# A change to a kernel

A Trainium2 kernel in raw Bass. Each change is traced through the code before it is run; then its result is given, and at the end why.

## The inputs

From the reference program:

~~~python
kernel_name = 'mk_hybrid_d2_jaxref_r8_632e92'
~~~

The reference program's inputs, by name, type and shape:

~~~text
L0_attn_a_X: float32 [2, 1024, 256]
L0_attn_a_Wq: float32 [256, 512]
L0_attn_a_Wk: float32 [256, 256]
L0_attn_a_Wv: float32 [256, 256]
L0_attn_a_Wo: float32 [512, 256]
L0_attn_b_Wq: float32 [256, 256]
L0_attn_b_Wk: float32 [256, 64]
L0_attn_b_Wv: float32 [256, 64]
L0_attn_b_Wproj: float32 [256, 256]
L0_ffn_W1: float32 [512, 256]
L0_ffn_b1: float32 [512]
L0_ffn_W2: float32 [512, 512]
L0_ffn_b2: float32 [512]
L0_ffn_W3: float32 [256, 512]
L0_ffn_b3: float32 [256]
L1_attn_a_Wq: float32 [256, 512]
L1_attn_a_Wk: float32 [256, 128]
L1_attn_a_Wv: float32 [256, 64]
L1_attn_a_Wo: float32 [256, 256]
L1_attn_a_lq1: float32 [16, 16]
L1_attn_a_lq2: float32 [16, 16]
L1_attn_a_lk1: float32 [16, 16]
L1_attn_a_lk2: float32 [16, 16]
L1_attn_a_rms_w: float32 [16]
L1_attn_b_Wq: float32 [256, 256]
L1_attn_b_Wk: float32 [256, 256]
L1_attn_b_Wv: float32 [256, 256]
L1_attn_b_Wo: float32 [256, 256]
L1_attn_b_Wbeta: float32 [256, 16]
L1_attn_b_ln_w: float32 [16, 16]
L1_attn_b_ln_b: float32 [16, 16]
L1_attn_b_Wg1: float32 [256, 16]
L1_attn_b_Wg2: float32 [16, 256]
L1_attn_b_norm_w: float32 [256]
L1_ffn_gate_W_packed: int32 [2048, 128]
L1_ffn_gate_scales: float32 [2048, 8]
L1_ffn_up_W_packed: int32 [2048, 128]
L1_ffn_up_scales: float32 [2048, 8]
L1_ffn_down_W_packed: int32 [256, 1024]
L1_ffn_down_scales: float32 [256, 64]
~~~

## The kernel

This version passes the check below. Parts that the changes do not touch are left out, as marked.

~~~python
from contextlib import ExitStack
import concourse.bass as bass
import numpy as np
from concourse import mybir
F32 = mybir.dt.float32
BF16 = mybir.dt.bfloat16
I32 = mybir.dt.int32
ALU = mybir.AluOpType
ACT = mybir.ActivationFunctionType
AX = mybir.AxisListType
ds = bass.ds
P = 128
B, T, C = 2, 1024, 256
TOK = B * T
TILES = TOK // P
BT = T // P
KC = C // P
QB = 512
# ... lines 19 to 22 left out
    def sem(self, name):
        s = self.nc.alloc_semaphore(name=f"{self.tag}_{name}")
        self.sems.append(s)
        return s
    def sb(self, name, shape, dt=F32):
        return self.stack.enter_context(self.nc.sbuf_tensor(f"{self.tag}_{name}", shape, dt))
# ... lines 29 to 33 left out
    ph = Phase(nc, "init")
# ... lines 35 to 61 left out
def norm_transpose(nc, m, tag, interleave=False, loads=None):
    ph = Phase(nc, tag)
# ... lines 64 to 74 left out
    with nc.Block() as block:
# ... lines 76 to 80 left out
        def _(dve):
# ... lines 82 to 87 left out
            def scale(q):
# ... lines 89 to 91 left out
                dve.scalar_tensor_tensor(shift[:, quarter(q)], mv[:, quarter(q), 0], -1.0, rstd[:, quarter(q)],
                                         ALU.mult, ALU.mult).then_inc(shifted, 1)
                for t in (4 * q, 4 * q + 1):
                    dve.tensor_scalar(xn[:, t, :], m.x[:, t, :], mv[:, t, 0:1], rstd[:, t:t + 1],
                                      ALU.subtract, ALU.mult).then_inc(scaled_d, 1)
# ... lines 97 to 123 left out
        def _(pe):
            for q in range(NQ):
                for c in range(KC):
                    for t in range(4):
# ... lines 128 to 131 left out
                        src = xn[:, 4 * q + t, c::2] if interleave else xn[:, 4 * q + t, c * P:(c + 1) * P]
                        last = pe.transpose(m.ps[:, 2 * q + c, t * P:(t + 1) * P], src, m.ident[:])
                    last.then_inc(turned, 1)
    ph.close()
def project_rope(nc, m, tag, w_d, tiles, wv_d, kv, hd, vpad, cos_d, sin_d, scr, v_sb):
    ph = Phase(nc, tag)
# ... lines 138 to 159 left out
    with nc.Block() as block:
# ... lines 161 to 188 left out
        def _(dve):
            def rotate(n):
# ... lines 191 to 193 left out
                dve.tensor_tensor(tc[:, a, :], m.ps[:, 2 * a, :], cos[:, at:at + QB], ALU.mult).then_inc(turned, 1)
                dve.tensor_tensor(ts[:, a, :], m.ps[:, 2 * a + 1, :], sin[:, at:at + QB], ALU.mult).then_inc(turned, 1)
# ... lines 196 to 201 left out
            def remainder(n):
# ... lines 203 to 207 left out
                dve.tensor_tensor(rest[:, a, :], r[:, a, :], parts[:, n % PB, 0, :], ALU.subtract).then_inc(low1, 1)
# ... lines 209 to 218 left out
        def _(pool):
            for n in range(len(items)):
                a = n % 2
                pool.wait_ge(mid, n + 1)
                pool.tensor_tensor(parts[:, n % PB, 2, :], rest[:, a, :], parts[:, n % PB, 1, :],
                                   ALU.subtract).then_inc(low2, 1)
# ... lines 225 to 249 left out
HG = 4
GB = 16 // HG
def pipelined(e, ops, per, iters, lead=8):
    def slot(i, s, end):
        for lag, fn in ops:
            if 0 <= s - lag < end:
                fn(i, s - lag)
    assert max(lag for lag, _ in ops) < lead <= per
    for s in range(lead):
        slot(0, s, per)
    with e.Fori(0, iters - 1) as i:
        for s in range(lead, per + lead):
            slot(i, s, per + lead)
    for s in range(lead, per + max(lag for lag, _ in ops)):
        slot(iters - 1, s, per)
def wait(e, sem, i, each, k):
    if isinstance(i, int):
        if i * each + k > 0:
            e.wait_ge(sem, i * each + k)
    else:
        assert k > 0
        e.wait_ge(sem, i * each + k)
def keep_warm(pe, m, bank, count):
    for _ in range(count):
        pe.matmul(m.ps[:, bank, :], m.ident_b[:], m.warm[:], start=True, stop=True)
def attention(nc, m, tag, scr, v_sb, wo_d, hd, kv_in_group, q_rows, scale, softcap):
    ph = Phase(nc, tag)
# ... lines 277 to 285 left out
    v_st = ph.sb("v_st", [P, 2, BT, kv_in_group, 32])
    e = ph.sb("e", [P, ER, HG, QB])
    y = ph.sb("y", [P, QB])
    rz = ph.sb("rz", [P, QB])
    y_raw = ph.sb("y_raw", [P, QB])
    if plain:
        q_row = ph.sb("q_row", [rows, 2, HG, T], BF16)
        k_row = ph.sb("k_row", [rows, 2, T], BF16)
        nm = ph.sb("nm", [P, 2, HG, BT])
        nm_two = ph.sb("nm_two", [P, HG, 2, 4])
        nmT = ph.sb("nmT", [HG * BT, P])
        nmp = ph.sb("nmp", [HG * BT, 3, P], BF16)
# ... lines 298 to 306 left out
    exped, masked, weighed = ph.sem("exped"), ph.sem("masked"), ph.sem("weighed")
# ... lines 308 to 312 left out
    NS, NQ = len(steps), T // QB
    PER, ITERS = 2 * NS, B * GB // 2
# ... lines 315 to 318 left out
    ROW_BANKS = (3, 5, 6)
    n4 = lambda u, k: 4 * u + k
    lo_of = lambda qb, kt: max(kt * P - qb * QB, 0)
    def place(u):
        g, s = u // NS, u % NS
        return g, g % 2, s, *steps[s], lo_of(*steps[s])
# ... lines 325 to 330 left out
    with nc.Block() as block:
        @block.sync
        def _(sp):
            sp.dma_start(wo[:], wo_d.rearrange("(j p) n -> p j n", p=P)).then_inc(wo_loaded, 16)
            def stage(g):
# ... lines 336 to 346 left out
                sp.dma_start(v_st[:, par, :, :, :], v_sb[:, b * BT:(b + 1) * BT,
# ... lines 348 to 372 left out
        def _(pe):
            pe.wait_ge(ones_set, 3 if plain else 1)
            pe.wait_ge(wo_loaded, 16)
            def row_piece(k):
                def run(i, u):
                    g, par, s, *_ = place(u)
                    n = 4 * s + k
                    h, t, key, keys, c = piece(n)
                    if n == 0:
                        pe.wait_ge(row_staged[par], i * (12 * 16) + (g // 2 + 1) * 12 * 16)
                    bank = ROW_BANKS[n4(u, k) % 3]
                    wait(pe, row_max, i, 4 * PER, n4(u, k) - 2)
                    last = pe.matmul(m.ps[:, bank, 0:keys], q_row[:, par, h, t * P:(t + 1) * P],
                                     k_row[:, par, key:key + keys], start=True, stop=True)
                    if c != 0:
                        last = pe.matmul(m.ps[:, bank, keys - P:keys], m.ident_b[:], m.later_k[:],
                                         start=False, stop=True, skip_group_check=True)
                    last.then_inc(row_scores, 1)
                return run
            def turn_maxima(i, u):
                g, par, s, *_ = place(u)
                if s == NS - 1:
                    wait(pe, max_step, i, 2 * SPLIT, g * SPLIT + 1)
                    wait(pe, o_added, i, 4 * NQ, 2 * (g - 1) * NQ + 2)
                    pe.transpose(m.ps[0:HG * BT, 7, 0:P], nm[:, par].rearrange("p h t -> p (h t)"), m.ident[:]).then_inc(max_turned, 1)
            def scores(p):
                def run(i, u):
                    g, par, s, qb, kt, lo = place(u)
                    if s == 0 and p == 0:
                        pe.wait_ge(staged[par], i * (16 * N_DMA) + (g // 2 + 1) * 16 * N_DMA)
                        if plain:
                            pe.wait_ge(max_staged, i * 96 + (g + 1) * 48)
                    if not plain:
                        wait(pe, s_read[p], i, PER, u)
                    for h in (2 * p, 2 * p + 1):
                        bank = n4(u, h) % 3 if plain else h
                        if plain:
                            wait(pe, s_read[0], i, 4 * PER, n4(u, h) - 2)
                        for st in range(stacks):
                            last = pe.matmul(m.ps[:, bank, lo:QB], k_st[:, par, h // share, st, kt * P:(kt + 1) * P],
                                             q_st[:, par, h, st, qb * QB + lo:(qb + 1) * QB],
                                             start=(st == 0), stop=(st == stacks - 1))
                        if plain and kt * P >= qb * QB:
                            last = pe.matmul(m.ps[:, bank, lo:lo + P], m.ident_b[:], m.later_q[:],
                                             start=False, stop=True, skip_group_check=True)
                        if plain:
                            last.then_inc(s_ready[0], 1)
                    if not plain:
                        last.then_inc(s_ready[p], 1)
                return run
            def weigh(i, u):
                g, par, s, qb, kt, lo = place(u)
                if plain:
                    wait(pe, s_read[0], i, 4 * PER, 4 * u + 4)
                else:
                    wait(pe, exped, i, PER, u + 1)
                if kt * P >= qb * QB and not plain:
                    wait(pe, masked, i, 2 * BT, g * BT + kt + 1)
# ... lines 431 to 436 left out
            def denominators(i, u):
                g, par, s, qb, *_ = place(u)
# ... lines 439 to 445 left out
            def spread_z(i, u):
                g, par, s, qb, *_ = place(u)
# ... lines 448 to 453 left out
            def project(half):
                def run(i, u):
                    g, par, s, qb, *_ = place(u)
                    if s not in ends:
                        return
                    bank = 7 if plain else 6 + half
                    wait(pe, y_scaled, i, 2 * NQ, g * NQ + qb + 1)
                    wait(pe, o_added, i, 4 * NQ, 2 * (g * NQ + qb) + half - (0 if plain else 1))
                    j = (i % 2) * 2 + g if isinstance(i, int) else (i + g // 2) % 2 * 2 + par
                    w = wo[:, j % GB, :] if isinstance(i, int) else wo[:, ds(j, 1), :].rearrange("p o c -> p (o c)")
                    for t in range(2):
                        q = (2 * half + t) * P
                        last = pe.matmul(m.ps[:, bank, t * C:(t + 1) * C], y[:, q:q + P], w, start=True, stop=True)
                    last.then_inc(o_ready, 1)
                return run
            if plain:
                pipelined(pe, [(2, turn_maxima), (0, row_piece(0)), (0, row_piece(1)), (15, scores(0)),
                               (0, row_piece(2)), (17, weigh), (15, scores(1)), (0, row_piece(3)), (18, spread_z),
                               (20, project(0)), (21, project(1))], PER, ITERS, lead=24)
            else:
                pipelined(pe, [(4, denominators), (0, scores(0)), (3, weigh), (0, scores(1)),
                               (7, project(0)), (8, project(1))], PER, ITERS, lead=12)
        @block.scalar
        def _(act):
            def from_scores(i, u):
                g, par, s, qb, kt, lo = place(u)
# ... lines 480 to 492 left out
            def exponential(i, u):
                g, par, s, qb, kt, lo = place(u)
                wait(act, s_read[1], i, PER, u + 1)
                tile = e[:, u % ER, :, lo:QB]
                act.activation(tile, tile, ACT.Exp, scale=softcap).then_inc(exped, 1)
            def copy_raw(i, u):
                g, par, s, qb, *_ = place(u)
# ... lines 500 to 503 left out
            if plain:
                pipelined(act, [(15, from_scores), (17, copy_raw)], PER, ITERS, lead=24)
            else:
                pipelined(act, [(0, from_scores), (1, exponential)], PER, ITERS)
        @block.gpsimd
        def _(pool):
# ... lines 510 to 517 left out
            else:
                pool.memset(ones[:], 1.0).then_inc(ones_set, 1)
                def mask(i, u):
                    g, par, s, qb, kt, lo = place(u)
                    if kt * P >= qb * QB:
                        wait(pool, exped, i, PER, u + 1)
                        tile = e[:, u % ER, :, lo:lo + P]
                        pool.tensor_tensor(tile, tile, m.keep[:, None, :].to_broadcast([P, HG, P]),
                                           ALU.mult).then_inc(masked, 1)
                pipelined(pool, [(1, mask)], PER, ITERS)
        @block.vector
        def _(dve):
            def maxima(i, u):
                g, par, s, *_ = place(u)
                for k in range(4):
                    h, t, key, keys, c = piece(4 * s + k)
                    if 4 * s + k == 0:
                        wait(dve, max_turned, i, 2, g - 1)
                    wait(dve, row_scores, i, 4 * PER, 4 * u + k + 1)
                    dst = nm[:, par, h, t:t + 1] if c is None else nm_two[:, h, c, t - 4:t - 3]
                    dve.tensor_reduce(dst, m.ps[:, ROW_BANKS[n4(u, k) % 3], 0:keys], AX.X, ALU.max, negate=True).then_inc(row_max, 1)
            def join_maxima(i, u):
                g, par, s, *_ = place(u)
                if s == NS - 1:
                    wait(dve, row_max, i, 4 * PER, 4 * u + 4)
                    dve.tensor_tensor(nm[:, par, :, 4:8], nm_two[:, :, 0, :], nm_two[:, :, 1, :],
                                      ALU.min).then_inc(max_step, 1)
            def split_maxima(i, u):
                g, par, s, *_ = place(u)
# ... lines 547 to 551 left out
                dve.tensor_copy(nmT[:], m.ps[0:HG * BT, 7, 0:P]).then_inc(max_step, 1)
# ... lines 553 to 555 left out
                dve.tensor_tensor(nmT[:], nmT[:], nmp[:, 0, :], ALU.subtract).then_inc(max_step, 1)
# ... lines 557 to 559 left out
                dve.tensor_tensor(nmp[:, 2, :], nmT[:], nmp[:, 1, :], ALU.subtract).then_inc(max_step, 1)
            def accrue(i, u):
                g, par, s, qb, kt, lo = place(u)
                wait(dve, exped, i, PER, u + 1)
                if kt * P >= qb * QB:
                    wait(dve, masked, i, 2 * BT, g * BT + kt + 1)
# ... lines 566 to 572 left out
            def read_y(i, u):
                g, par, s, qb, *_ = place(u)
# ... lines 575 to 578 left out
            def read_z(i, u):
                g, par, s, qb, *_ = place(u)
# ... lines 581 to 583 left out
            def invert(part, parts):
                def run(i, u):
                    g, par, s, qb, *_ = place(u)
                    if s in ends:
                        n = g * NQ + qb
                        if plain:
                            wait(dve, z_spread, i, 2 * NQ, n + 1)
                        else:
                            wait(dve, z_copied, i, 2 * NQ, n + 1)
                        wait(dve, y_scaled, i, 2 * NQ, n)
                        cols = slice(part * QB // parts, (part + 1) * QB // parts)
                        dve.reciprocal(rz[:, cols], m.ps[:, 7, cols] if plain else z_raw[:, cols]).then_inc(inverse, 1)
                return run
            def normalise(parts):
                def run(i, u):
                    g, par, s, qb, *_ = place(u)
                    if s in ends:
                        n = g * NQ + qb
                        wait(dve, inverse, i, 2 * NQ * parts, (n + 1) * parts)
                        wait(dve, o_ready, i, 4 * NQ, 2 * n)
                        dve.tensor_tensor(y[:], y_raw[:], rz[:], ALU.mult).then_inc(y_scaled, 1)
                return run
            def add(half):
                def run(i, u):
                    g, par, s, qb, *_ = place(u)
                    if s not in ends:
                        return
                    wait(dve, o_ready, i, 4 * NQ, 2 * (g * NQ + qb) + half + 1)
                    b = (i * 2 + g) // GB if isinstance(i, int) else (i + g // 2) // 2
                    rows_x = m.x[:, ds(b * BT + (qb * 4 + 2 * half), 2), :]
                    dve.tensor_tensor(rows_x, rows_x, m.ps[:, 7 if plain else 6 + half, :]
                                      .rearrange("p (t c) -> p t c", c=C), ALU.add).then_inc(o_added, 1)
                return run
            if plain:
                pipelined(dve, [(0, maxima), (18, invert(0, 4)), (18, invert(1, 4)), (19, invert(2, 4)), (19, invert(3, 4)),
                                (19, normalise(4)), (20, add(0)), (21, add(1)), (0, join_maxima), (2, split_maxima)],
                          PER, ITERS, lead=24)
            else:
                pipelined(dve, [(3, accrue), (3, read_y), (4, read_z), (4, invert(0, 4)), (5, invert(1, 4)), (6, invert(2, 4)),
                                (6, invert(3, 4)), (6, normalise(4)), (7, add(0)), (8, add(1))], PER, ITERS, lead=12)
# ... lines 624 to 628 left out
def wait_from(e, sem, i, each, k=0):
# ... lines 630 to 632 left out
def relu_ffn(nc, m, tag, w1_d, b1_d, w2_d, b2_d, w3_d, b3_d):
    ph = Phase(nc, tag)
# ... lines 635 to 657 left out
    with nc.Block() as block:
# ... lines 659 to 664 left out
        def _(pe):
            pe.wait_ge(loaded, 96)
            def block_of(i):
                for o in range(HT):
                    wait_from(pe, r1, i, HT)
                    for k in range(KC):
                        last = pe.matmul(m.ps[:, o, :], w1[:, k, o * P:(o + 1) * P], m.xnT[:, k, ds(i * QB, QB)],
# ... lines 672 to 704 left out
        def _(dve):
            dve.wait_ge(b3_added, TILES)
            def block_of(i):
                for t in range(HT):
                    wait_from(dve, p3, i, HT, t + 1)
                    row = m.x[:, ds(i * HT + t, 1), :]
# ... lines 711 to 714 left out
def gated_ffn(nc, m, a, tag, unpack):
    ph = Phase(nc, tag)
# ... lines 717 to 743 left out
    with nc.Block() as block:
        @block.tensor
        def _(pe):
            def first(i, n):
# ... lines 748 to 751 left out
                for w, bank, done in ((0, 0, gate), (1, 2, up)):
                    for k in range(2):
                        last = pe.matmul(m.ps[:, bank + n % 2, :], m.w[:, w, k, cols], m.xnT[:, k, ds(i * QB, QB)],
# ... lines 755 to 791 left out
        def _(pool):
            for p, (c, odd) in enumerate(parts):
# ... lines 794 to 796 left out
                pool.tensor_tensor(factor[:, p % 2], factor[:, p % 2], columns(scale, c), ALU.mult).then_inc(factored, 1)
        @block.vector
        def _(dve):
# ... lines 800 to 807 left out
            def convert(p):
# ... lines 809 to 814 left out
                else:
                    dve.sem_inc(step, 1)
# ... lines 817 to 822 left out
                dve.scalar_tensor_tensor(columns(m.w[:, :, odd, :], c), v, -16.0, factor[:, p % 2],
                                         ALU.add, ALU.mult).then_inc(converted, 1)
            def block_of(i):
                for n in range(NT):
                    if unpack and isinstance(i, int) and n + 4 < len(parts):
                        convert(n + 4)
                    wait_from(dve, gelued, i, NT, n + 1)
                    wait_from(dve, up, i, NT, n + 1)
                    if n >= 2:
                        wait_from(dve, down, i, NT, n - 1)
                    dve.tensor_tensor(it[:, n % 2, :], ge[:, n % 2, :], m.ps[:, 2 + n % 2, :],
                                      ALU.mult).then_inc(gated, 1)
                wait_from(dve, down, i, NT, NT)
                x_block = m.x[:, ds(i * 4, 4), :]
                dve.tensor_tensor(x_block, x_block, m.ps[:, 4:8, 0:C], ALU.add).then_inc(added, 4)
            if unpack:
                dve.wait_ge(loaded, 16 * 27)
                split_codes(0)
                for p in range(4):
                    convert(p)
            in_blocks(dve, NB, block_of)
    ph.close()
def diff_attention(nc, m, a, tag, scr, v_sb):
    ph = Phase(nc, tag)
    HD, U = 16, HG * BT
    QUADS = 2 * U // HG
    EB = 4
    PER, ITERS = 2 * U, GB
    q_st = ph.sb("q_st", [96, 2, 2 * HG, T], BF16)
    k_st = ph.sb("k_st", [96, 2, 2, T], BF16)
# ... lines 853 to 864 stand in the diff
    pr = ph.sb("pr", [P, 2, T])
    prT = ph.sb("prT", [P, 2 * HG, T])
    outT = ph.sb("outT", [P, P])
# ... lines 868 to 875 stand in the diff
    inv2, scaled, mixable = ph.sem("inv2"), ph.sem("scaled"), ph.sem("mixable")
    def place(u):
# ... lines 878 to 884 stand in the diff
    def short_second(u):
        return 1 if 1 <= u % U < U // 2 else 0
    with nc.Block() as block:
        @block.sync
        def _(sp):
            for n, name in enumerate(("lq1", "lk1", "lq2", "lk2")):
                sp.dma_start(lv[:, n, :], a[name].partition_broadcast(P)).then_inc(lam_loaded, 16)
            for g in range(2 * GB):
                if g >= 2:
                    sp.wait_ge(valued, BT * (g - 1))
                j, b = g // 2, g % 2
                tok = slice(b * T, (b + 1) * T)
                for n in range(6):
                    sp.dma_start(q_st[n * HD:(n + 1) * HD, b, :, :],
                                 scr[Q_PARTS[n], j * 128:(j + 1) * 128, tok]
                                 .rearrange("(h d) t -> d h t", d=HD)).then_inc(staged[b], 16)
                    sp.dma_start(k_st[n * HD:(n + 1) * HD, b, :, :],
                                 scr[K_PARTS[n], 512 + j * 32:512 + (j + 1) * 32, tok]
                                 .rearrange("(h d) t -> d h t", d=HD)).then_inc(staged[b], 16)
                sp.dma_start(v_st[:, b, :, :], v_sb[:, b * BT:(b + 1) * BT, j, :]).then_inc(staged[b], 16)
        @block.tensor
        def _(pe):
            def score(s):
                def run(i, u):
                    b, h, t, L = place(u)
                    if u % U == 0 and s == 0:
                        pe.wait_ge(staged[b], (i + u // PER) * (16 * 13) + 16 * 13)
                    wait(pe, exped[s], i, PER, u - short_second(u))
                    for cc in range(t // 4 + 1):
                        bank = 2 * s + (u % 2 if t < 4 else cc)
                        n = min(QB, L - cc * QB)
                        last = pe.matmul(m.ps[:, bank, 0:n], q_st[:, b, 2 * h + s, t * P:(t + 1) * P],
                                         k_st[:, b, s, cc * QB:cc * QB + n], start=True, stop=True)
                    last = pe.matmul(m.ps[:, bank, n - P:n], m.ident_b[:], m.later_k[:],
                                     start=False, stop=True, skip_group_check=True)
                    last.then_inc(scored[s], 1)
                return run
            def turn(i, u):
                b, h, t, L = place(u)
                for x in range(2):
                    wait(pe, copied[x], i, COPIES[x], copies(u - short_second(u), x))
                keep_warm(pe, m, 4 + (u % 2 if t < 4 else 0), 2)
                wait(pe, p_done, i, PER, u + 1)
                for kb in range(t + 1):
                    bank = 4 + (u % 2 if t < 4 else kb // 4)
                    last = pe.transpose(m.ps[:, bank, (kb % 4) * P:(kb % 4 + 1) * P],
                                        pr[:, u % 2, kb * P:(kb + 1) * P], m.ident[:])
                last.then_inc(turned, 1)
            def value(part):
                def run(i, u):
                    b, h, t, L = place(u)
                    if h != HG - 1:
                        return
                    if part == 0:
                        for x in range(2):
                            wait(pe, copied[x], i, COPIES[x], copies(u + 1, x))
                        wait(pe, out_copied, i, QUADS, u // HG)
                    for kb in range((t + 1) * part // 3, (t + 1) * (part + 1) // 3):
                        for hq in range(HG):
                            last = pe.matmul(m.ps[32 * hq:32 * hq + 32, 6, 0:P], v_st[:, b, kb, :],
                                             prT[:, (u - h + hq) % (2 * HG), kb * P:(kb + 1) * P],
                                             start=(kb == 0), stop=(kb == t))
                    if part == 2:
                        last.then_inc(valued, 1)
                return run
            def turn_back(i, u):
                if u % HG == HG - 1:
                    wait(pe, out_copied, i, QUADS, u // HG + 1)
                    wait(pe, scaled, i, QUADS, u // HG)
                    pe.transpose(m.ps[:, 7, 0:P], outT[:], m.ident[:]).then_inc(returned, 1)
            pipelined(pe, [(0, score(0)), (5, turn), (0, score(1)), (6, value(0)), (7, value(1)), (8, value(2)),
                           (10, turn_back)], PER, ITERS, lead=14)
        def copy_turned(e, x):
            def run(i, u):
                b, h, t, L = place(u)
                if copier(u) != x:
                    return
                wait(e, turned, i, PER, u + 1)
                wait(e, valued, i, QUADS, u // HG - 1)
                src = m.ps[:, 4 + u % 2, 0:L] if t < 4 else m.ps[:, 4:6, :].rearrange("p a n -> p (a n)")[:, 0:L]
                (e.copy if x else e.tensor_copy)(prT[:, u % (2 * HG), 0:L], src).then_inc(copied[x], 1)
            return run
        @block.scalar
        def _(act):
            act.wait_ge(lam_step, 2)
            act.activation(dots[:], dots[:], ACT.Exp).then_inc(lam_step, 1)
# ... lines 971 to 977 stand in the diff
                    act.activation(e[:, u % EB, s, 0:L], src, ACT.Exp, bias=nm[:, u % EB, s:s + 1],
                                   accum_out=z[:, u % EB, s:s + 1]).then_inc(exped[s], 1)
                return run
            def softmax(i, u):
                b, h, t, L = place(u)
                wait(act, lowered, i, PER, u + 1)
                wait(act, turned, i, PER, u - 1)
                act.activation(pr[:, u % 2, 0:L], t2[:, u % 2, 0:L], ACT.Exp, bias=low[:, u % EB:u % EB + 1],
                               scale=-1.0).then_inc(p_done, 1)
            def copy_out(i, u):
                if u % HG == HG - 1:
                    wait(act, valued, i, QUADS, u // HG + 1)
                    wait(act, returned, i, QUADS, u // HG)
                    act.copy(outT[:], m.ps[:, 6, 0:P]).then_inc(out_copied, 1)
            pipelined(act, [(0, exps(0)), (4, softmax), (5, copy_turned(act, 1)), (0, exps(1)), (9, copy_out)],
# ... lines 993 to 1010 stand in the diff
            dve.tensor_tensor(lv[:, 0, :], lv[:, 0, :], lv[:, 1, :], ALU.mult).then_inc(lam_step, 1)
            dve.tensor_tensor(lv[:, 2, :], lv[:, 2, :], lv[:, 3, :], ALU.mult).then_inc(inv, 1)
            dve.wait_ge(lam_step, 1)
            dve.wait_ge(inv, 1)
# ... lines 1015 to 1052 stand in the diff
                if h != HG - 1:
                    return
                wait(dve, returned, i, QUADS, u // HG + 1)
                out = m.ps[:, 7, 0:P].rearrange("p (h d) -> p h d", h=HG)
                dve.reciprocal(rz2[:], out[:, :, HD]).then_inc(inv2, 1)
                wait(dve, inv2, i, QUADS, u // HG + 1)
# ... lines 1059 to 1066 stand in the diff
    w = ph.sb("w", [P, KC, C])
    g = ph.sb("g", [P, C])
    sq = ph.sb("sq", [P, TILES, C])
    mu = ph.sb("mu", [P, TILES, 16])
    ms = ph.sb("ms", [P, TILES, 16])
    yT = ph.sb("yT", [P, 2, KC, QB])
    eps_t = ph.sb("eps", [P, 2])
    loaded, step, eps_set = ph.sem("loaded"), ph.sem("step"), ph.sem("eps_set")
    y_loaded = [ph.sem(f"y_loaded{q}") for q in range(4)]
    centred, squared, summed, root = ph.sem("centred"), ph.sem("squared"), ph.sem("summed"), ph.sem("root")
    gained, based, squared2, summed2 = ph.sem("gained"), ph.sem("based"), ph.sem("squared2"), ph.sem("summed2")
    root2, ready = ph.sem("root2"), ph.sem("ready")
    turned, copied, product, added = ph.sem("turned"), ph.sem("copied"), ph.sem("product"), ph.sem("added")
    NQ = TILES // 4
    y = m.y_tok
    of = lambda t, q: t[:, 4 * q:4 * q + 4]
    heads = lambda t, q: of(t, q).rearrange("p t (h d) -> p t h d", d=16)
    wide = lambda t, q: of(t, q)[:, :, :, None].to_broadcast([P, 4, 16, 16])
    def slots(ops):
        for s in range(NQ + max(lag for lag, _ in ops)):
            for lag, fn in ops:
                if 0 <= s - lag < NQ:
                    fn(s - lag)
    with nc.Block() as block:
# ... lines 1091 to 1097 left out
        def _(dve):
# ... lines 1099 to 1103 left out
            def centre(q):
                dve.wait_ge(y_loaded[q], 16)
                then(dve.tensor_reduce(of(mu, q), heads(y, q), AX.X, ALU.add))
                dve.scalar_tensor_tensor(heads(y, q), wide(mu, q), -1.0 / 16, heads(y, q),
                                         ALU.mult, ALU.add).then_inc(centred, 1)
            def variance(q):
                dve.wait_ge(squared, q + 1)
                dve.tensor_reduce(of(mu, q), heads(sq, q), AX.X, ALU.add).then_inc(summed, 1)
            def gain(q):
                dve.wait_ge(root, q + 1)
                then(dve.reciprocal(of(mu, q), of(mu, q)))
                then(dve.tensor_tensor(heads(y, q), heads(y, q), wide(mu, q), ALU.mult))
                dve.tensor_tensor(of(y, q), of(y, q), of(m.gain, q), ALU.mult).then_inc(gained, 1)
            def mean_square(q):
                dve.wait_ge(squared2, q + 1)
                dve.tensor_reduce(of(ms, q), heads(sq, q), AX.X, ALU.add).then_inc(summed2, 1)
            def scale(q):
# ... lines 1121 to 1124 left out
                then(dve.scalar_tensor_tensor(of(sq, q), of(y, q), factor, g[:, None, :].to_broadcast([P, 4, C]),
                                              ALU.mult, ALU.mult))
                dve.tensor_tensor(heads(sq, q), heads(sq, q), wide(ms, q), ALU.mult).then_inc(ready, 1)
# ... lines 1128 to 1143 left out
        def _(act):
# ... lines 1145 to 1157 left out
            def copy(q):
# ... lines 1159 to 1162 left out
                act.copy(yT[:, q % 2], m.ps[:, b:b + 2, :]).then_inc(copied, 1)
# ... lines 1164 to 1169 left out
        def _(pe):
            def turn(q):
                pe.wait_ge(ready, q + 1)
                if q >= 2:
                    pe.wait_ge(copied, q - 1)
# ... lines 1175 to 1179 left out
            def project(q):
                pe.wait_ge(copied, q + 1)
# ... lines 1182 to 1196 left out
def ttt_project(nc, m, a, tag):
    ph = Phase(nc, tag)
# ... lines 1199 to 1218 left out
    target, turned, copied, stored = ph.sem("target"), ph.sem("turned"), ph.sem("copied"), ph.sem("stored")
    based = ph.sem("based")
    qT, kT = m.xnT, m.kT
    with nc.Block() as block:
        @block.gpsimd
        def _(pool):
            pool.wait_ge(acts, 2)
            pool.wait_ge(turned, 8)
            bc = lambda n: lw[:, n:n + 1, :].to_broadcast([P, TILES, C])
            pool.tensor_tensor(m.base[:], m.base[:], bc(1), ALU.add).then_inc(based, 1)
            pool.wait_ge(based, 1)
            pool.tensor_tensor(m.base[:], m.base[:], m.gain[:], ALU.mult).then_inc(based, 1)
            pool.wait_ge(based, 2)
            pool.tensor_tensor(m.gain[:], m.gain[:], bc(0), ALU.mult)
        @block.sync
        def _(sp):
            sp.wait_ge(acts, 3)
            sp.wait_ge(keyed, 1)
            def chunked(dst, src, cols):
                for g in range(NG):
                    half, b = g // B, g % B
                    for j in range(P // CH):
                        sp.dma_start(dst[:, j::P // CH, g, :], src[j * CH:(j + 1) * CH, b * BT:(b + 1) * BT,
# ... lines 1242 to 1247 left out
        def _(pe):
# ... lines 1249 to 1255 left out
            for t in range(TILES):
# ... lines 1257 to 1260 left out
                for bank, col, n in ((0, 0, C), (1, C, 2 * C), (2, 3 * C, 16)):
                    for c in range(KC):
                        pe.matmul(m.ps[:, s + bank, 0:n], m.xnT[:, c, t * P:(t + 1) * P], w[:, c, col:col + n],
# ... lines 1264 to 1267 left out
            for src in (m.base, k_flat):
                if src is k_flat:
                    pe.wait_ge(keyed, 1)
                for c in range(KC):
                    for q in range(4):
                        if n >= 8:
                            pe.wait_ge(copied, n - 7)
# ... lines 1275 to 1277 left out
                        for t in range(4):
                            last = pe.transpose(m.ps[:, n % 8, t * P:(t + 1) * P],
                                                src[:, 4 * q + t, c * P:(c + 1) * P], m.ident[:])
# ... lines 1281 to 1283 left out
        def _(act):
# ... lines 1285 to 1298 left out
            for n in range(16):
# ... lines 1300 to 1302 left out
                act.copy(dst[:, (q % 2) * 32:(q % 2 + 1) * 32, c * B + q // 2, :],
                         m.ps[:, n % 8, :].rearrange("p (n c) -> p n c", c=CH)).then_inc(copied, 1)
        @block.vector
        def _(dve):
            for t in range(TILES):
# ... lines 1308 to 1313 left out
                dve.tensor_tensor(sq[:], k_flat[:, t, :], k_flat[:, t, :], ALU.mult).then_inc(target, 1)
                dve.wait_ge(target, t + 1)
                dve.tensor_reduce(kn[:, t, :], sq[:].rearrange("p (h d) -> p h d", d=CH), AX.X, ALU.add).then_inc(norm, 1)
# ... lines 1317 to 1322 left out
            bc = kn[:, :, :, None].to_broadcast([P, TILES, 16, CH])
            dve.tensor_tensor(kf, kf, bc, ALU.mult).then_inc(keyed, 1)
            dve.wait_ge(keyed, 1)
            dve.wait_ge(loaded, 80)
            for q in range(4):
                part = v[:, 4 * q:4 * q + 4, :, 0:CH]
                by_head = lambda x: x.rearrange("p t (h d) -> p t h d", d=CH)
                spread = lambda n: by_head(lw[:, n:n + 1, :].to_broadcast([P, 4, C]))
                dve.tensor_tensor(part, by_head(k_flat[:, 4 * q:4 * q + 4, :]), part, ALU.subtract).then_inc(read_d, 1)
# ... lines 1332 to 1334 left out
                dve.tensor_tensor(part, part, spread(0), ALU.mult).then_inc(target, 1)
# ... lines 1336 to 1344 left out
def ttt_scan(nc, m, a, tag):
    ph = Phase(nc, tag)
# ... lines 1347 to 1352 left out
    S = ph.sb("S", [P, NG, CH])
# ... lines 1354 to 1359 left out
    var, root, inv, rate = (s4(x) for x in ("var", "root", "inv", "rate"))
# ... lines 1361 to 1378 left out
    bc = lambda x: x[:, :, None].to_broadcast([P, NG, CH])
# ... lines 1380 to 1395 left out
    with nc.Block() as block:
# ... lines 1397 to 1494 left out
        def _(dve):
# ... lines 1496 to 1501 left out
            dve.tensor_tensor(w2[:], w2[:], w2[:], ALU.mult).then_inc(prepared, 1)
# ... lines 1503 to 1505 left out
            def gradient(n):
# ... lines 1507 to 1509 left out
                dve.tensor_reduce(var[:], sq[:], AX.X, ALU.add).then_inc(chain, 1)
                reach(dve, rooted, n + 1)
                dve.reciprocal(inv[:], root[:]).then_inc(chain, 1)
                done(n, 2)
                dve.tensor_tensor(hat[:], kh, bc(inv), ALU.mult).then_inc(chain, 1)
                now = tb[:, n, :, CH]
                dve.scalar_tensor_tensor(rate[:], inv[:], -2.0, now, ALU.mult,
                                         ALU.mult).then_inc(scaled, 1)
                done(n, 3)
                dve.tensor_tensor(gw.rearrange("p (h b) e -> p h b e", b=B),
                                  hat[:].rearrange("p (h b) e -> p h b e", b=B),
                                  w2[:, :, None, :].to_broadcast([P, 2, B, CH]), ALU.mult).then_inc(chain, 1)
# ... lines 1522 to 1525 left out
                dve.tensor_tensor(pg, gw, hat[:], ALU.mult).then_inc(chain, 1)
                done(n, 6)
                dve.tensor_reduce(sums[:], gp[:], AX.X, ALU.add).then_inc(chain, 1)
                done(n, 7)
                dve.scalar_tensor_tensor(hm[:], hat[:], -1.0 / CH, bc(sums[:, 1, :]), ALU.mult, ALU.mult).then_inc(chain, 1)
                dve.scalar_tensor_tensor(vv[:], bc(sums[:, 0, :]), -1.0 / CH, gw, ALU.mult, ALU.add).then_inc(chain, 1)
# ... lines 1532 to 1536 left out
                dve.tensor_tensor(u[:], vv[:], bc(rate), ALU.mult).then_inc(u_ready, 1)
            def mask(n):
                reach(dve, at_ready, n + 1)
                reach(dve, qh_ready, n - 1)
                dve.tensor_tensor(at[:, n % 2], m.ps[:, 4 + n % 2, 0:NG * PAIR].rearrange("p (g c) -> p g c", c=PAIR),
                                  tri[:, None, :].to_broadcast([P, NG, PAIR]), ALU.mult).then_inc(at_done, 1)
# ... lines 1543 to 1549 left out
            in_turns(dve, [(1, receive), (1, gradient), (0, mask), (1, advance)], NCH)
    ph.close()
def store_x(nc, m, out_d):
    ph = Phase(nc, "store")
# ... lines 1554 to 1566 left out
        def sb(name, shape, dt=F32):
            return ctx.enter_context(nc.sbuf_tensor(name, shape, dt))
# ... lines 1569 to 1576 left out
        m.ps = ctx.enter_context(nc.psum_tensor("ps", [P, 8, 512], F32))
# ... lines 1578 to 1583 left out
def STAGES(nc, m, a):
# ... lines 1585 to 1598 left out
    def attn_diff():
        with nc.sbuf_tensor("y_tok", [P, TILES, C], F32) as m.y_tok:
# ... lines 1601 to 1603 left out
            norm_project(nc, m, "od", a["wo_d"], a["rms_d"], 1e-8, 1.0 - (0.8 - 0.6 * float(np.exp(-0.3 * 0))))
# ... lines 1605 to 1615 left out
def rope_tables(hd, interleaved, factor=1.0):
    inv = (1.0 / np.float32(10000.0) ** (np.arange(0, hd, 2, dtype=np.float32) / np.float32(hd))).astype(np.float32)
    ang = np.arange(T, dtype=np.float32)[:, None] * inv[None, :]
    cos, sin = np.cos(ang).T, np.sin(ang).T
    if interleaved:
        cos, sin = np.repeat(cos, 2, 0), np.stack([-sin, sin], 1).reshape(hd, T)
    else:
        cos, sin = np.concatenate([cos, cos]), np.concatenate([-sin, sin])
    cos, sin = cos * np.float32(factor), sin * np.float32(factor)
    return (np.ascontiguousarray(np.tile(cos, (P // hd, 1)), np.float32),
            np.ascontiguousarray(np.tile(sin, (P // hd, 1)), np.float32))
# ... lines 1627 to 1629 left out
def lay_out(i):
    f = {k: np.asarray(v) for k, v in i.items()}
    cat = lambda *p: np.ascontiguousarray(np.concatenate(p, 1))
# ... lines 1633 to 1641 left out
    wo = np.zeros((16, 32, C), np.float32)
# ... lines 1643 to 1645 left out
    d["w1"], d["w2"], d["w3"] = (np.ascontiguousarray(f[f"L0_ffn_W{n}"].T) for n in (1, 2, 3))
    d["b1"], d["b2"] = (np.ascontiguousarray(f[f"L0_ffn_b{n}"].reshape(4, P).T) for n in (1, 2))
# ... lines 1648 to 1653 left out
    d["rms_d"] = np.tile(f["L1_attn_a_rms_w"], 16)
# ... lines 1655 to 1658 left out
    d["ln_w_rows"] = np.ascontiguousarray(np.repeat(ln_w.reshape(2, 8, 1, 16), 16, 2).reshape(2, P, 16).transpose(1, 0, 2))
    def hidden(p):
        return np.ascontiguousarray(p.T.reshape(-1, MLP // 256, P, 2).transpose(0, 1, 3, 2).reshape(-1, MLP))
    d["gate_p"], d["up_p"] = hidden(f["L1_ffn_gate_W_packed"]), hidden(f["L1_ffn_up_W_packed"])
    d["gate_s"], d["up_s"] = hidden(f["L1_ffn_gate_scales"]), hidden(f["L1_ffn_up_scales"])
    d["down_p"] = np.ascontiguousarray(f["L1_ffn_down_W_packed"].T)
    d["down_s"] = np.ascontiguousarray(f["L1_ffn_down_scales"].T.reshape(8, 8, C).transpose(1, 0, 2).reshape(8, MLP))
# ... lines 1666 to 1682 left out
~~~

## The check

Each version is built for the chip and then run in the instruction-level simulator with its race detector on. The run must end, and the outputs must be finite and agree with the reference within bounds. A version can fail by a data race, a semaphore race, a deadlock, NaN or inf, wrong values, a read of memory that it has not written, or a refusal by the build. The simulator fills memory that was never written with NaN and refuses most reads of bytes that still belong to an earlier tile.

## Change 1, to the kernel above

~~~diff
--- before.py
+++ after.py
@@ -853,12 +853,13 @@
     v_st = ph.sb("v_st", [P, 2, BT, 32])
     lv = ph.sb("lv", [P, 4, 256])
     dots = ph.sb("dots", [P, 2, 16])
-    nlam = ph.sb("nlam", [P, 16])
+    nlam = ph.sb("nlam", [P, 16, 2])
     nm = ph.sb("nm", [P, EB, 2])
     e = ph.sb("e", [P, EB, 2, T])
     z = ph.sb("z", [P, EB, 2])
     rz = ph.sb("rz", [P, EB, 2])
     c = ph.sb("c", [P, EB])
+    pair = ph.sb("pair", [P, EB, 2])
     t2 = ph.sb("t2", [P, 2, T])
     low = ph.sb("low", [P, EB])
     rz2 = ph.sb("rz2", [P, HG])
@@ -868,8 +869,8 @@
     lam_loaded, lam_step = ph.sem("lam_loaded"), ph.sem("lam_step")
     staged = [ph.sem("staged0"), ph.sem("staged1")]
     two = lambda name: [ph.sem(name + "0"), ph.sem(name + "1")]
-    scored, maxed, exped, copied = two("scored"), two("maxed"), two("exped"), two("copied")
-    masked = ph.sem("masked")
+    scored, exped, copied = two("scored"), two("exped"), two("copied")
+    maxed, negated, masked = ph.sem("maxed"), ph.sem("negated"), ph.sem("masked")
     inv, coef, mixed, lowered = ph.sem("inv"), ph.sem("coef"), ph.sem("mixed"), ph.sem("lowered")
     p_done, turned, valued = ph.sem("p_done"), ph.sem("turned"), ph.sem("valued")
     out_copied, returned = ph.sem("out_copied"), ph.sem("returned")
@@ -878,7 +879,7 @@
         b, t, h = (u // U) % 2, (u // HG) % BT, u % HG
         return b, h, t, (t + 1) * P
     def copier(u):
-        return 0 if (u // HG) % BT < 4 and u % 2 == 0 else 1
+        return 1 if u % 4 == 0 else 0
     def copies(u, x):
         return sum(copier(v) == x for v in range(u))
     COPIES = (copies(2 * U, 0), copies(2 * U, 1))
@@ -971,7 +972,7 @@
             def exps(s):
                 def run(i, u):
                     b, h, t, L = place(u)
-                    wait(act, maxed[s], i, PER, u + 1)
+                    wait(act, maxed, i, PER, u + 1)
                     wait(act, lowered, i, PER, u - (EB - 1))
                     src = m.ps[:, 2 * s + u % 2, 0:L] if t < 4 else \
                         m.ps[:, 2 * s:2 * s + 2, :].rearrange("p a n -> p (a n)")[:, 0:L]
@@ -993,18 +994,27 @@
                       PER, ITERS, lead=14)
         @block.gpsimd
         def _(pool):
+            def coefficients(i, u):
+                hh = i * HG + (u % HG + HG * (u // PER))
+                k = u % EB
+                wait(pool, inv, i, PER, u + 1)
+                pool.tensor_tensor(pair[:, k, :], rz[:, k, :], nlam[:, ds(hh, 1), :].rearrange("p o s -> p (o s)"),
+                                   ALU.mult).then_inc(negated, 1)
+                wait(pool, negated, i, PER, u + 1)
+                pool.tensor_tensor(c[:, k:k + 1], pair[:, k, 1:2], z[:, k, 0:1], ALU.mult).then_inc(coef, 1)
+            def scale_second(i, u):
+                b, h, t, L = place(u)
+                k = u % EB
+                wait(pool, coef, i, PER, u + 1)
+                pool.tensor_tensor(e[:, k, 1, 0:L], e[:, k, 1, 0:L], c[:, k:k + 1].to_broadcast([P, L]),
+                                   ALU.mult).then_inc(mixed, 1)
             def mask(i, u):
                 b, h, t, L = place(u)
                 wait(pool, exped[0], i, PER, u + 1)
                 tile = e[:, u % EB, 0, t * P:L]
                 pool.tensor_tensor(tile, tile, m.later_k[:], ALU.add).then_inc(masked, 1)
-            def scale_second(i, u):
-                b, h, t, L = place(u)
-                k = u % EB
-                wait(pool, coef, i, 2 * PER, 2 * u + 1)
-                pool.tensor_tensor(e[:, k, 1, 0:L], e[:, k, 1, 0:L], c[:, k:k + 1].to_broadcast([P, L]),
-                                   ALU.mult).then_inc(mixed, 1)
-            pipelined(pool, [(0, mask), (1, scale_second)], PER, ITERS, lead=14)
+            pool.wait_ge(lam_step, 6)
+            pipelined(pool, [(0, mask), (1, coefficients), (1, scale_second)], PER, ITERS, lead=14)
         @block.vector
         def _(dve):
             dve.wait_ge(lam_loaded, 64)
@@ -1015,38 +1025,33 @@
             dve.tensor_reduce(dots[:], lv[:, 0:4:2, :].rearrange("p n (h d) -> p n h d", d=HD), AX.X,
                               ALU.add).then_inc(lam_step, 1)
             dve.wait_ge(lam_step, 3)
-            dve.tensor_tensor(nlam[:], dots[:, 1, :], dots[:, 0, :], ALU.subtract).then_inc(lam_step, 1)
+            dve.tensor_tensor(nlam[:, :, 1], dots[:, 1, :], dots[:, 0, :], ALU.subtract).then_inc(lam_step, 1)
             dve.wait_ge(lam_step, 4)
-            dve.tensor_scalar(nlam[:], nlam[:], float(0.8 - 0.6 * float(np.exp(-0.3 * 0))), None,
+            dve.memset(nlam[:, :, 0], -1.0).then_inc(lam_step, 1)
+            dve.tensor_scalar(nlam[:, :, 1], nlam[:, :, 1], float(0.8 - 0.6 * float(np.exp(-0.3 * 0))), None,
                               ALU.subtract).then_inc(lam_step, 1)
-            dve.wait_ge(lam_step, 5)
-            def maxima(s):
-                def run(i, u):
-                    b, h, t, L = place(u)
-                    wait(dve, scored[s], i, PER, u + 1)
-                    src = m.ps[:, 2 * s + u % 2, 0:L] if t < 4 else \
-                        m.ps[:, 2 * s:2 * s + 2, :].rearrange("p a n -> p (a n)")[:, 0:L]
-                    dve.tensor_reduce(nm[:, u % EB, s:s + 1], src, AX.X, ALU.max, negate=True).then_inc(maxed[s], 1)
-                return run
-            def coefficients(i, u):
-                hh = i * HG + (u % HG + HG * (u // PER))
+            dve.wait_ge(lam_step, 6)
+            def maxima(i, u):
+                b, h, t, L = place(u)
+                wait(dve, scored[0], i, PER, u + 1)
+                wait(dve, scored[1], i, PER, u + 1)
+                src = m.ps[:, u % 2:u % 2 + 3:2, 0:L] if t < 4 else \
+                    m.ps[:, 0:4, :].rearrange("p (s a) n -> p s (a n)", s=2)[:, :, 0:L]
+                dve.tensor_reduce(nm[:, u % EB, :], src, AX.X, ALU.max, negate=True).then_inc(maxed, 1)
+            def invert(i, u):
                 k = u % EB
                 wait(dve, exped[0], i, PER, u + 1)
                 wait(dve, exped[1], i, PER, u + 1)
                 dve.reciprocal(rz[:, k, :], z[:, k, :]).then_inc(inv, 1)
-                wait(dve, inv, i, PER, u + 2)
-                dve.scalar_tensor_tensor(c[:, k:k + 1], rz[:, k, 1:2], nlam[:, ds(hh, 1)], z[:, k, 0:1],
-                                         ALU.mult, ALU.mult).then_inc(coef, 1)
-                dve.tensor_scalar(rz[:, k, 0:1], rz[:, k, 0:1], -1.0, None, ALU.mult).then_inc(coef, 1)
             def mix(i, u):
                 b, h, t, L = place(u)
                 k = u % EB
-                wait(dve, coef, i, 2 * PER, 2 * u + 2)
+                wait(dve, negated, i, PER, u + 1)
                 wait(dve, mixed, i, PER, u + 1)
                 wait(dve, masked, i, PER, u + 1)
                 wait(dve, p_done, i, PER, u - 1)
                 dve.sem_inc(mixable, 1)
-                dve.tensor_tensor_reduce(t2[:, u % 2, 0:L], e[:, k, 0, 0:L], e[:, k, 1, 0:L], rz[:, k, 0:1], 3.0e38,
+                dve.tensor_tensor_reduce(t2[:, u % 2, 0:L], e[:, k, 0, 0:L], e[:, k, 1, 0:L], pair[:, k, 0:1], 3.0e38,
                                          ALU.add, ALU.min, low[:, k:k + 1]).then_inc(lowered, 1)
             def result(i, u):
                 b, h, t, L = place(u)
@@ -1059,8 +1064,8 @@
                 cols = ds((i + u // PER) * (HG * HD), HG * HD)
                 dve.tensor_tensor(m.y_tok[:, b * BT + t, cols].rearrange("p (h d) -> p h d", h=HG), out[:, :, 0:HD],
                                   rz2[:, :, None].to_broadcast([P, HG, HD]), ALU.mult).then_inc(scaled, 1)
-            pipelined(dve, [(0, maxima(0)), (3, mix), (5, copy_turned(dve, 0)), (1, coefficients), (0, maxima(1)),
-                            (11, result)], PER, ITERS, lead=14)
+            pipelined(dve, [(0, maxima), (3, mix), (5, copy_turned(dve, 0)), (1, invert), (11, result)],
+                      PER, ITERS, lead=14)
     ph.close()
 def norm_project(nc, m, tag, w_d, g_d, eps, factor, ttt=None):
     ph = Phase(nc, tag)
~~~

### Trace

1. The hunks, in diff order.
- Buffers: `nlam` becomes [P,16,2], and `pair` [P,EB,2] is new.
- Semaphores: `maxed` becomes a single semaphore, and `negated` is new.
- `copier`: engine 1 (scalar) now takes `u % 4 == 0`, and the vector engine takes the rest.
- `exps`: waits on the single `maxed`.
- gpsimd: new `coefficients` (reads `rz`, `nlam`, `z`; writes `pair`, `c`; increments `negated`, `coef`). `scale_second` waits `coef` at `u + 1`. A `lam_step` 6 wait stands in front.
- - vector prologue: `nlam[:, :, 1]` holds minus lambda, a memset puts -1 in `nlam[:, :, 0]`, and the wait becomes 6.
- vector: the two `maxima` become one over both halves. `invert` replaces `coefficients`. `mix` waits `negated` and reads `pair[:, k, 0:1]`.
- vector op list: `maxima`, `mix`, `copy_turned`, `invert`, `result`.

2. Buffer growth: `nlam` gains 64 bytes per partition and `pair` takes 32. This is small, so no sum is needed.

3. `lam_step`. The vector product of `lv[:, 0]` and `lv[:, 1]` gives 1, and the `tensor_reduce` gives 2. Scalar waits 2 and its `Exp` gives 3. The subtraction gives 4, then memset and `tensor_scalar` give 5 and 6. The memset writes column 0 and `tensor_scalar` writes column 1, so they do not overlap. `tensor_scalar` reads column 1 after `dve.wait_ge(lam_step, 4)`. Value 6 needs all six increments, so `pool.wait_ge(lam_step, 6)` orders every later gpsimd read of `nlam`.

4. Merged `maxima`. For t < 4, `m.ps[:, u % 2:u % 2 + 3:2, 0:L]` takes banks 0 and 2, or 1 and 3, the same banks that `2 * s + u % 2` gives. For t >= 4 the rearrange gives [P,2,1024], cut to L. The output `nm[:, u % EB, :]` is [P,2]. Both `scored` semaphores are waited first. Both exps wait `maxed >= u + 1`, which counts one reduction per u, so the removed pair of semaphores leaves no dangling wait. There is one PSUM tensor input, which the Trainium skill's PSUM page allows to VectorE.

5. Does the merge make a cycle? At slot u the tensor queue runs `score(0)(u)`, `turn(u-5)`, `score(1)(u)`. `turn(u-5)` needs `p_done` u-4, from softmax(u-5) at scalar slot u-1. That needs `lowered` u-4, from `mix(u-5)` at vector slot u-2. It also needs `copied` for at most u-6, which copies issue at slot u-1. All of this precedes `maxima(u)`. `mix(u-5)` needs `mixed` u-4, from gpsimd slot u-4. No cycle appears.

6. `copier`. In each quad u % 4 = 0 is copied by scalar and 1, 2, 3 by vector. `COPIES` and `copies` derive from the same function, with 2U = PER = 64 trips, so COPIES = (48, 16). The waits in `turn` and `value` use those counts, so they match the increments. The source banks 4 and 5 are guarded by `turned` before the copy and by `copied` before the next turn. This closes.

7. gpsimd operands: `rz`, `nlam`, `pair`, `z`, `c`, `e` are all SBUF, so the rule that GpSimd has no PSUM access is kept. `nlam[:, ds(hh, 1), :]` is [P,2] after the rearrange, matching `rz[:, k, :]`. `hh` for i = 0, u = 0 is 0. For the last i = 3, u = 63 it is 12 + 3 + 0 = 15, within 16.

8. Who orders `rz` before gpsimd reads it? The writer is `dve.reciprocal(rz[:, k, :], z[:, k, :]).then_inc(inv, 1)`. The reader follows `wait(pool, inv, i, PER, u + 1)`. Is the count of `inv` zero when the pipeline starts? The printed, unchanged prologue has `dve.tensor_tensor(lv[:, 2, :], lv[:, 2, :], lv[:, 3, :], ALU.mult).then_inc(inv, 1)` and `dve.wait_ge(inv, 1)`. So `inv` is already 1 before any reciprocal. The removed code fits that: it waited `inv` at `u + 2`.

9. With real numbers, i = 0.
- u = 0: the wait is `inv >= 1`, met by the prologue product alone. invert(0) would bring 2.
- u = 1: the wait is 2, met by invert(0), while the read is of `rz[:, 1, :]`, which invert(1) writes to reach 3.
- Middle, i = 2, u = 10: the wait is 128 + 11 = 139; invert at that trip makes 1 + 128 + 11 = 140.
- Last, i = 3, u = 63: the wait is 256; the last reciprocal makes 257.

Each trip is one short, so the wait never covers the reciprocal whose result is read.

10. Could another edge cover it? Before `coefficients(0)` gpsimd runs `mask(1)`, which waits `exped[0] >= 2`. exps(0) at u = 1 waits `maxed >= 2`, so `maxima(1)` has completed. But the vector order in slot 1 is `maxima(1)`, then `invert(0)`, so the reciprocal comes after that point and nothing in the chain passes through it. `lam_step` 6 is earlier still. On gpsimd, `wait(pool, negated, ...)` and the `coef` wait only order gpsimd with itself. The likely timing (a short reciprocal against an activation) may let good bytes be there, but that is no ordering. The write of `rz[:, 0, :]` and its read are unordered.

11. A consequence: `scale_second` rewrites `e[:, k, 1, 0:L]` and formerly reached `exped[1]` through `coef`, `inv` and `invert`. The new chain reaches only invert(u-1), hence only `exped[1] >= u`. On most trips `mask(u+1)` brings `exped[0] >= u + 2`, later on scalar's queue than exps(1)(u). In the final epilogue no `mask` of a later u exists, so the second exponential's write to `e` is also left without a covering wait there.

12. `pair` reuse: `coefficients(u+4)` overwrites the slot that `mix(u)` reads. Its wait, even one short, implies invert(u+3), at vector slot u+4. There `mix(u+1)` is issued earlier, and its wait on `lowered` through exps covers slot reuse: mask(u+4) needs exps(0)(u+4), which needs `lowered >= u + 1`. This closes. `mix` waits `negated >= u + 1`, which is the `pair` write for u, so that closes too.

13. Weighing: the off-by-one on `inv` is in force from the first trip on every schedule and is a cross-engine read of `rz` with no ordering edge. The `e` gap in step 11 comes later, from the same cause. Wrong values or NaN would need an actual late reciprocal, which the usual timing makes unlikely. The forecast is that the race detector reports gpsimd's read of `rz` against the vector reciprocal.

Verdict before the run: it fails with a data race (chance of passing: 4 in 100).

### Result

The version failed with a data race.

~~~text
RaceCondition: Single-core race (core 0)
READ(ad_rz) without proper synchronization with prior op WRITE(ad_rz) which is DVE instruction #1317, but this READ is only synchronized with DVE instructions through #1316.
Prior Instruction I-15336 : DVE Reciprocal wait:S[ad_exped1]>=1 out=[dt.float32@ad_rz_set:[[8, 128], [1, 2]]] in=[dt.float32@ad_z_set:[[8, 128], [1, 2]]]  update:S[ad_inv]++1
Current Instruction I-14092 :  PL TensorTensor wait:S[ad_inv]>=1 out=[dt.float32@ad_pair_set:[[8, 128], [1, 2]]] in=[dt.float32@ad_rz_set:[[8, 128], [1, 2]], dt.float32@ad_nlam_set:[[32, 128], [1, 2]]] op=AluOpType.mult  update:S[ad_negated]++1
~~~

## Trying a fix

Steps 8 and 9 found this: the message's `S[ad_inv]>=1` is met by the prologue's product, so the gpsimd read of `ad_rz` is ordered only through DVE #1316, not reciprocal #1317. The wait in `coefficients` must count one more, which also closes step 11's gap.

~~~diff
--- before.py
+++ after.py
@@ -998,5 +998,5 @@
                 hh = i * HG + (u % HG + HG * (u // PER))
                 k = u % EB
-                wait(pool, inv, i, PER, u + 1)
+                wait(pool, inv, i, PER, u + 2)
                 pool.tensor_tensor(pair[:, k, :], rz[:, k, :], nlam[:, ds(hh, 1), :].rearrange("p o s -> p (o s)"),
                                    ALU.mult).then_inc(negated, 1)
~~~

With `u + 2` the first wait is 2 and the last 192 + 65 = 257, exactly what the prologue and 256 reciprocals supply, so no wait overshoots. `invert(u)` waits both `exped`, so `scale_second` again follows the second exponential. The stricter wait needs vector slot u + 1, whose `mix(u - 2)` needs only an earlier gpsimd trip, so no cycle appears. A fault hidden behind the first race, in the merged maxima or `copier`, remains the risk. Chance of passing: 90 in 100.

The patched version passed the check.

The run confirms that the one line removes the reported race and that no hidden fault stops the check; the patched version was not run on a chip. The patch cures the fault: gpsimd now waits for the reciprocal it reads. It gives up only the unsafe early start and keeps change 1 whole. The merged `maxima` and the new `copier` were not tested alone. One phrase before the run said too little: `mix(u - 2)` needs not only an earlier gpsimd trip but also `p_done` from `softmax(u - 4)`, which is an earlier trip too, so the conclusion that no cycle appears stands.

## Why change 1 failed

The deciding rule comes from the code's arithmetic: where a wait alone has to order a read after its producer, its threshold must exceed every count reachable without that producer. Before the change the reciprocal and its reader shared the vector engine, and the reader waited for `u + 2`. The Trainium skill's architecture page calls unsynchronised access to the same memory by independent engines a real hazard, so a chip is exposed too, though timing may hide it (not run).

The trace in hindsight. The forecast was right. Step 8 decided it by finding the increment of `inv` in the prologue, and step 9 did the counting, which recounts correctly. Step 10 ruled out a second edge through `mask(1)`, in line with the message.

One name in step 11 is wrong: before the change the path to `exped[1]` ran through the reciprocal in the vector engine's `coefficients`, since `invert` did not yet exist in this phase. Its conclusion stands. Step 11's second gap, `e` on the last trip, was not reported. The patched version does not have it: `u + 2` reaches `invert(u)` and so `exped[1] >= u + 1`. Whether the check would have named it is not known. The timing remarks in steps 10 and 13 are guesses.

To carry over. When a wait moves to another engine or its threshold changes, recount its semaphore from the first increment, one-off prologue increments included, and check that the threshold cannot be met before the producer of that same trip, unless another edge already orders that producer before the reader.
